# A change to a kernel

A Trainium2 kernel in raw Bass. Each change is traced through the code before it is run; then its result is given, and at the end why.

## The inputs

The reference program's inputs, by name, type and shape:

~~~text
L0_attn_x: float32 [1, 4096, 256]
L0_attn_Wq: float32 [256, 256]
L0_attn_bq: float32 [256]
L0_attn_Wk: float32 [256, 256]
L0_attn_bk: float32 [256]
L0_attn_Wv: float32 [256, 256]
L0_attn_bv: float32 [256]
L0_attn_Wo: float32 [256, 256]
L0_attn_bo: float32 [256]
L0_ffn_w1_w: float32 [1024, 256]
L0_ffn_w1_s: float32 [1024]
L0_ffn_w2_w: float32 [1024, 256]
L0_ffn_w2_s: float32 [1024]
L0_ffn_h1_w: float32 [1024, 1024]
L0_ffn_h1_s: float32 [1024]
L0_ffn_h2_w: float32 [1024, 1024]
L0_ffn_h2_s: float32 [1024]
L0_ffn_w3_w: float32 [256, 1024]
L0_ffn_w3_s: float32 [256]
~~~

## The kernel

This version passes the check below. Parts that the changes do not touch are left out, as marked.

~~~python
import concourse.bass as bass
from concourse import mybir
from contextlib import ExitStack
import numpy as np
F32 = mybir.dt.float32
F32R = mybir.dt.float32r
BF16 = mybir.dt.bfloat16
ACT = mybir.ActivationFunctionType
ALU = mybir.AluOpType
AX = mybir.AxisListType
P = 128
T = 4096
D = 256
DH = D // P
HEADS = 16
HD = D // HEADS
CH = 512
NCH = T // CH
TPC = CH // P
NT = T // P
QUAD = 4
NQUAD = HEADS // QUAD
F = 1024
FK = F // P
VW = HD + 1
VROW = HEADS * VW + (32 - VW)
PARTS = 3
TERMS = [(0, 0), (0, 1), (1, 0), (1, 1), (0, 2), (2, 0)]
SROWS = HD * len(TERMS)
TURN = -1
TURN_LAG = 4
SLACK = 28 * CH
FIRST_AHEAD = 3
RING_R = 4
RING_K = 3
RING_P = 4
MASKED = -1e30
EPS = 1e-5
def project(nc, io, qp_d, kp_d, v_d):
    with ExitStack() as ctx:
        def sb(name, shape, dt=F32):
            return ctx.enter_context(nc.sbuf_tensor("pr_" + name, shape, dt))
        def sem(name):
            return ctx.enter_context(nc.semaphore("pr_" + name))
# ... lines 45 to 61 left out
        main_ps = [ctx.enter_context(nc.psum_tensor(f"pr_main{i}", [P, CH], F32)) for i in range(2)]
        rot_ps = [ctx.enter_context(nc.psum_tensor(f"pr_rot{i}", [P, CH], F32)) for i in range(2)]
        v_ps = [ctx.enter_context(nc.psum_tensor(f"pr_v{i}", [P, 2, D], F32)) for i in range(2)]
# ... lines 65 to 77 left out
        PAIRS = 2 * DH
# ... lines 79 to 86 left out
            def load(u, n):
                act.dma_start(xt[:, u, :, :], io["xT"][n]).then_inc(x_loaded[u], 16)
                act.dma_start(cos[:, u, :], io["cos"][n]).then_inc(tables_loaded[u], 16)
                act.dma_start(sin[:, u, :], io["sin"][n]).then_inc(tables_loaded[u], 16)
# ... lines 91 to 98 left out
        def _(pool):
            nc.gpsimd.memset(vals[:, :, :, :, :], 1.0).then_inc(v_ones, 1)
        @block.tensor
        def _(pe):
            pe.wait_ge(weights_ready, 6)
            with pe.Fori(0, NCH // 2) as it:
                for u in range(2):
                    pe.wait_ge(x_loaded[u], it * 16 + 16)
                    for i, (w, wr) in enumerate(((wq, wqr), (wk, wkr))):
                        for half in range(DH):
                            cols = slice(half * P, (half + 1) * P)
                            pe.wait_ge(pair_taken, it * 2 * PAIRS + PAIRS * u + DH * i + half + 1)
                            for bank, weight in ((main_ps[half], w), (rot_ps[half], wr)):
                                for c in range(DH):
                                    last = nc.tensor.matmul(bank[:, :], weight[:, c, cols], xt[:, u, c, :],
                                                            start=(c == 0), stop=(c == DH - 1))
                            last.then_inc(pair_ready, 1)
                        pe.wait_ge(v_taken, it * 4 + 2 * u + i + 1)
                        for j in range(2):
                            tile = slice((2 * i + j) * P, (2 * i + j + 1) * P)
                            for c in range(DH):
                                last = nc.tensor.matmul(v_ps[i][:, j, :], xt[:, u, c, tile], wv[:, c, :],
                                                        start=(c == 0), stop=(c == DH - 1))
                        last.then_inc(v_ready, 1)
        @block.vector
        def _(dve):
            dve.sem_inc(pair_taken, 2)
            dve.sem_inc(v_taken, 2)
            dve.wait_ge(weights_loaded, 6 * 16)
            nc.vector.tensor_scalar(wq[:, :, :], wq[:, :, :], HD ** -0.5, None, ALU.mult).then_inc(weights_ready, 1)
            nc.vector.tensor_scalar(bias[:, 0:2 * DH], bias[:, 0:2 * DH], HD ** -0.5, None,
                                    ALU.mult).then_inc(weights_ready, 1)
            dve.wait_ge(weights_ready, 2)
            for w, wr in ((wq, wqr), (wk, wkr)):
                src = w[:, :, :].rearrange("p c (h e d) -> p (c h) e d", e=2, d=HD // 2)
                dst = wr[:, :, :].rearrange("p c (h e d) -> p (c h) e d", e=2, d=HD // 2)
                nc.vector.tensor_scalar(dst[:, :, 0, :], src[:, :, 1, :], -1.0, None, ALU.mult).then_inc(weights_ready, 1)
                nc.vector.tensor_copy(dst[:, :, 1, :], src[:, :, 0, :]).then_inc(weights_ready, 1)
            for i in range(2):
                b = bias[:, (2 * i + 1) * DH:(2 * i + 2) * DH]
                nc.vector.tensor_scalar(b, b, sign[:, 0:1], None, ALU.mult).then_inc(step, 1)
            dve.wait_ge(step, 2)
            dve.wait_ge(v_ones, 1)
            with dve.Fori(0, NCH // 2) as it:
                for u in range(2):
                    dve.wait_ge(tables_loaded[u], it * 32 + 32)
                    for i in range(2):
                        for half in range(DH):
# ... lines 147 to 151 left out
                            nc.vector.scalar_tensor_tensor(out=t1[:, :], in0=main_ps[s][:, :], scalar=bias[:, b0:b0 + 1],
                                                           in1=cos[:, u, :], op0=ALU.add, op1=ALU.mult)
                            nc.vector.scalar_tensor_tensor(out=t2[:, :], in0=rot_ps[s][:, :],
                                                           scalar=bias[:, b0 + DH:b0 + DH + 1], in1=sin[:, u, :],
                                                           op0=ALU.add, op1=ALU.mult).then_inc(pair_taken, 1)
                            dve.wait_ge(pair_taken, it * 2 * PAIRS + m + 1 + 2)
                            nc.vector.tensor_tensor(full[:, :], t1[:, :], t2[:, :], ALU.add).then_inc(step, 1)
                            dve.wait_ge(step, steps + 1)
                            dve.wait_ge(parts_stored[s], it * 192 + 48 * (2 * u + i) + 48)
# ... lines 161 to 171 left out
                        for j in range(2):
                            last = nc.vector.tensor_tensor(
                                vals[:, i, j, :, 0:HD], v_ps[i][:, j, :].rearrange("p (h d) -> p h d", d=HD),
                                bv[:, :].rearrange("p (h d) -> p h d", d=HD), ALU.add)
                        last.then_inc(v_taken, 1)
        @block.sync
        def _(sp):
# ... lines 179 to 181 left out
            with sp.Fori(0, NCH // 2) as it:
                for u in range(2):
                    for i, dst in enumerate((qp_d, kp_d)):
                        for half in range(DH):
                            m = PAIRS * u + DH * i + half
# ... lines 187 to 198 left out
def attend_plan():
    blocks = []
    for quad in range(NQUAD):
        blocks += [(quad, c) for c in (range(NCH) if quad % 2 == 0 else reversed(range(NCH)))]
    units = [(n, i, h, s) for n, (_, c) in enumerate(blocks) for i in range(TPC) for h in range(QUAD) for s in range(c + 1)]
    groups = [(n, j) for n, (_, c) in enumerate(blocks) for j in range(TPC * (c + 1))]
    last_unit = {x[0]: k for k, x in enumerate(units)}
    turn_after = {min(k + TURN_LAG, len(units) - 1): n for n, k in last_unit.items()}
    rows = []
    for k, x in enumerate(units):
        rows.append(x)
        if k in turn_after:
            rows.append((turn_after[k], TURN, 0, 0))
    return blocks, rows, groups
def row_width(c, i, s):
    return CH if s < c else (i + 1) * P
def key_start(c, j):
    return max(0, j * P - c * CH)
def rows_before_keys(blocks, rows, groups):
    turn_at = {n: r for r, (n, i, _, _) in enumerate(rows) if i == TURN}
    size = [QUAD * TPC * (c * CH + (TPC + 1) * P // 2) for _, c in blocks]
    total = sum(size)
    before, r, row_cols, key_cols, start = [], 0, 0, 0, 0
    for n, j in groups:
        c = blocks[n][1]
        for h in range(QUAD):
            if (j, h) == (0, 0):
                start = key_cols
            rise = size[n + 1] if n + 1 < NQUAD * NCH else 0
            goal = min(total, start + size[n] + SLACK + (key_cols - start) * rise // size[n])
            while r < len(rows) and (row_cols < goal or rows[r][1] == TURN):
                m, i, _, s = rows[r]
                row_cols += 0 if i == TURN else row_width(blocks[m][1], i, s)
                r += 1
            assert r > turn_at[n]
            before.append(r)
            key_cols += CH - key_start(c, j)
    assert r == len(rows)
    return before
def attend(nc, io, qp_d, kp_d, v_d, max_d, o_d, front, prep):
    blocks, rows, groups = attend_plan()
    before = rows_before_keys(blocks, rows, groups)
    NB = len(blocks)
    NG = len(groups)
    last_row = {n: r for r, (n, i, _, _) in enumerate(rows) if i != TURN}
    turn_at = {n: r for r, (n, i, _, _) in enumerate(rows) if i == TURN}
    last_group = {n: g for g, (n, _) in enumerate(groups)}
    out_after = {min(g + 1, NG - 1): n for n, g in last_group.items()}
    MR = PARTS * QUAD * TPC
    PREP_QUAD = NQUAD - 1
    prep_block = blocks.index((PREP_QUAD, NCH - 1))
    rows_done = min(g for g in range(NG) if before[QUAD * g + QUAD - 1] == len(rows))
    with ExitStack() as ctx:
        def sb(name, shape, dt=F32):
            return ctx.enter_context(nc.sbuf_tensor("at_" + name, shape, dt))
        def sem(name):
            return ctx.enter_context(nc.semaphore("at_" + name))
        qst = [front.qst, sb("q_stack1", [P, NCH, QUAD, CH], BF16)]
        kst = [front.kst, sb("k_stack1", [P, QUAD, T], BF16)]
        vq = [front.vq, sb("values1", [P, NT * QUAD * VW + 32 - VW])]
        probs = sb("probs", [P, RING_P, QUAD, CH])
        outs = sb("outs", [P, 2, CH])
        ident32, mask32 = front.ident32, front.mask32
        ident = sb("ident", [P, P], BF16)
        mask = sb("mask", [P, P], BF16)
        segmax = sb("segmax", [P, 2, QUAD * TPC, NCH])
        negmax = sb("negmax", [P, QUAD * TPC])
        maxrest = sb("maxrest", [P, QUAD * TPC])
        maxparts = sb("maxparts", [P, 2, PARTS, QUAD * TPC], BF16)
        maxrows = sb("maxrows", [MR, 2, P], BF16)
        row_ps = [ctx.enter_context(nc.psum_tensor(f"at_row{i}", [P, CH], F32)) for i in range(RING_R)]
        key_ps = [ctx.enter_context(nc.psum_tensor(f"at_key{i}", [P, CH], F32)) for i in range(RING_K)]
        o_ps = ctx.enter_context(nc.psum_tensor("at_o", [P, CH], F32))
        consts_loaded = sem("consts_loaded")
        consts_ready = sem("consts_ready")
        pad_ready = sem("pad_ready")
        ones_ready = [sem(f"ones_ready{u}") for u in range(2)]
        first_loaded = [sem(f"first_loaded{c}") for c in range(NCH)]
        stacks_loaded = [sem(f"stacks_loaded{q}") for q in range(NQUAD)]
        values_loaded = [sem(f"values_loaded{q}") for q in range(NQUAD)]
        rows_ready = sem("rows_ready")
        rows_taken = sem("rows_taken")
        split = sem("split")
        maxparts_ready = sem("maxparts_ready")
# ... lines 283 to 291 left out
        def _(pool):
            def load(u, quad):
                q_v = qp_d.rearrange("a (q h d) n t -> a q d h n t", q=NQUAD, d=HD)
                k_v = kp_d.rearrange("a (q h d) n t -> a q d h (n t)", q=NQUAD, d=HD)
                for r, (qa, ka) in enumerate(TERMS):
                    part = slice(r * HD, (r + 1) * HD)
                    for h in range(QUAD):
                        pool.dma_start(qst[u][part, :, h, :], q_v[qa, quad, :, h]).then_inc(stacks_loaded[quad], 16)
                    pool.dma_start(kst[u][part, :, :], k_v[ka, quad]).then_inc(stacks_loaded[quad], 16)
            def load_values(u, quad):
                pool.dma_start(vq[u][:, 0:NT * QUAD * VW], v_d[quad].rearrange("p n i e -> p (n i e)")
                               ).then_inc(values_loaded[quad], 16)
            load_values(0, 0)
            for u in range(2):
                nc.gpsimd.memset(vq[u][:, NT * QUAD * VW:], 0.0).then_inc(pad_ready, 1)
                pool.wait_ge(pad_ready, u + 1)
                nc.gpsimd.memset(kst[u][SROWS:SROWS + PARTS, :, :], 1.0).then_inc(ones_ready[u], 1)
                pool.wait_ge(ones_ready[u], 1)
            pool.wait_ge(first_loaded[NCH - 1], 12 * 16)
# ... lines 311 to 320 left out
        def _(sp):
            q_v = qp_d.rearrange("a (q h d) n t -> a q d n h t", q=NQUAD, d=HD)
            k_v = kp_d.rearrange("a (q h d) n t -> a q d n h t", q=NQUAD, d=HD)
            def load_first(c):
                for r, (qa, ka) in enumerate(TERMS):
                    part = slice(r * HD, (r + 1) * HD)
                    sp.dma_start(qst[0][part, c, :, :], q_v[qa, 0, :, c]).then_inc(first_loaded[c], 16)
                    sp.dma_start(kst[0][part, :, c * CH:(c + 1) * CH], k_v[ka, 0, :, c]).then_inc(first_loaded[c], 16)
            def store_max(n):
                u, c = blocks[n][0] % 2, blocks[n][1]
                sp.wait_ge(rows_taken, turn_at[n] + 1)
                sp.dma_start(max_d[n].rearrange("a (r x) -> (a r) x", x=P), maxrows[:, n % 2, :]).then_inc(max_spilled, 16)
                sp.wait_ge(max_spilled, 16 * (n + 1))
                if n >= 4:
                    sp.wait_ge(max_stored[n % 4], 16 * (n // 4))
                sp.dma_start(qst[u][SROWS:SROWS + PARTS, c, :, :].rearrange("a h t -> a (h t)"), max_d[n]
                             ).then_inc(max_stored[n % 4], 16)
            def store_out(n):
                quad, c = blocks[n]
                sp.wait_ge(out_taken, n + 1)
                sp.dma_start(o_d[c, quad, :, :], outs[:, n % 2, :]).then_inc(out_stored[n % 2], 16)
            load_first(0)
            sp.dma_start(ident32[:, :], io["ident"]).then_inc(consts_loaded, 16)
            sp.dma_start(mask32[:, :], io["mask"]).then_inc(consts_loaded, 16)
            for c in range(1, FIRST_AHEAD):
                load_first(c)
            done = 0
            for g in range(NG):
                for h in range(QUAD):
                    for r in range(done, before[QUAD * g + h]):
                        n, i, _, _ = rows[r]
                        if i == TURN:
                            store_max(n)
                            if n + FIRST_AHEAD < NCH:
                                load_first(n + FIRST_AHEAD)
                    done = before[QUAD * g + h]
                if g in out_after:
                    n = out_after[g]
                    store_out(n)
                    if n == prep_block:
                        sp.wait_ge(prep.filled, 1)
                        prep.load_consts(sp)
                    if n == prep_block + 1:
# ... lines 364 to 368 left out
            for i in range(2):
                sp.wait_ge(out_stored[i], 16 * (NB // 2))
        @block.tensor
        def _(pe):
            def row_unit(r):
                n, i, h, s = rows[r]
                if r >= RING_R:
                    pe.wait_ge(rows_taken, r - RING_R + 1)
                bank = row_ps[r % RING_R]
                if i == TURN:
                    pe.wait_ge(maxparts_ready, n + 1)
                    nc.tensor.matmul(bank[0:MR, 0:P], maxparts[:, n % 2, :, :].rearrange("p a r -> p (a r)"), ident[:, :],
                                     start=True, stop=True).then_inc(rows_ready, 1)
                    return
                quad, c = blocks[n]
                u = quad % 2
                w = row_width(c, i, s)
                last = nc.tensor.matmul(bank[:, 0:w], qst[u][0:SROWS, c, h, i * P:(i + 1) * P],
                                        kst[u][0:SROWS, h, s * CH:s * CH + w], start=True, stop=(s < c))
                if s == c:
                    last = nc.tensor.matmul(bank[:, w - P:w], mask[:, :], ident[:, :], start=False, stop=True)
                last.then_inc(rows_ready, 1)
            def key_unit(g, h):
                n, j = groups[g]
                quad, c = blocks[n]
                u = quad % 2
                m = QUAD * g + h
                q0 = key_start(c, j)
                if m >= RING_K:
                    pe.wait_ge(probs_ready, m - RING_K + 1)
                bank = key_ps[m % RING_K]
                last = nc.tensor.matmul(bank[:, q0:CH], kst[u][0:SROWS + PARTS, h, j * P:(j + 1) * P],
                                        qst[u][0:SROWS + PARTS, c, h, q0:CH], start=True, stop=(j < TPC * c))
                if j >= TPC * c:
                    last = nc.tensor.matmul(bank[:, q0:q0 + P], ident[:, :], mask[:, :], start=False, stop=True)
                last.then_inc(keys_ready, 1)
            def values(g):
                n, j = groups[g]
                quad, c = blocks[n]
                u = quad % 2
                q0 = key_start(c, j)
                if j == 0 and n > 0:
                    pe.wait_ge(out_taken, n)
                if j == 0 and n % NCH == 0:
                    pe.wait_ge(values_loaded[quad], 16)
                pe.wait_ge(probs_ready, QUAD * (g + 1))
                for h in range(QUAD):
                    at = j * QUAD * VW + h * VW
                    last = nc.tensor.matmul(o_ps[32 * h:32 * h + 32, q0:CH], vq[u][:, at:at + 32],
                                            probs[:, g % RING_P, h, q0:CH], start=(j == 0), stop=(g == last_group[n]))
                last.then_inc(probs_used, 1)
            pe.wait_ge(consts_ready, 2)
            pe.wait_ge(pad_ready, 2)
            done = 0
            for g, (n, j) in enumerate(groups):
                for h in range(QUAD):
                    for r in range(done, before[QUAD * g + h]):
                        m, i, head, s = rows[r]
                        if (i, head, s) == (0, 0, 0):
                            quad, c = blocks[m]
                            if quad == 0:
                                pe.wait_ge(first_loaded[c], 12 * 16)
# ... lines 431 to 433 left out
                    done = before[QUAD * g + h]
                    if j == 0 and h == 0:
                        if n % NCH == 0 and n < 2 * NCH:
                            pe.wait_ge(ones_ready[n // NCH], 1)
                        pe.wait_ge(max_stored[n % 4], 16 * (n // 4 + 1))
                    key_unit(g, h)
                if g > 0:
                    values(g - 1)
                i = g - rows_done - 4
                if i == 0:
                    pe.wait_ge(rows_taken, len(rows))
                if 0 <= i < TPC:
                    prep.project(pe, 0, i, row_ps[i // 2])
                if i == 12:
                    prep.turn(pe, 0, row_ps)
            values(NG - 1)
        @block.vector
        def _(dve):
            def segment(r):
                n, i, h, s = rows[r]
                w = row_width(blocks[n][1], i, s)
                dve.wait_ge(rows_ready, r + 1)
                nc.vector.tensor_reduce(segmax[:, n % 2, h * TPC + i, s:s + 1], row_ps[r % RING_R][:, 0:w],
                                        op=ALU.max, axis=AX.X).then_inc(rows_taken, 1)
            def finish(n):
                c = blocks[n][1]
                dve.wait_ge(rows_taken, last_row[n] + 1)
                nc.vector.tensor_reduce(negmax[:, :], segmax[:, n % 2, :, 0:c + 1], op=ALU.max, axis=AX.X, negate=True
                                        ).then_inc(split, 1)
                dve.wait_ge(split, 4 * n + 1)
                nc.vector.tensor_copy(maxparts[:, n % 2, 0, :], negmax[:, :]).then_inc(split, 1)
                dve.wait_ge(split, 4 * n + 2)
                nc.vector.tensor_tensor(maxrest[:, :], negmax[:, :], maxparts[:, n % 2, 0, :], ALU.subtract).then_inc(split, 1)
                dve.wait_ge(split, 4 * n + 3)
                nc.vector.tensor_copy(maxparts[:, n % 2, 1, :], maxrest[:, :]).then_inc(split, 1)
                dve.wait_ge(split, 4 * n + 4)
                nc.vector.tensor_tensor(maxparts[:, n % 2, 2, :], maxrest[:, :], maxparts[:, n % 2, 1, :], ALU.subtract
                                        ).then_inc(maxparts_ready, 1)
            def take_turn(r):
                n = rows[r][0]
                dve.wait_ge(rows_ready, r + 1)
                if n >= 2:
                    dve.wait_ge(max_spilled, 16 * (n - 1))
                nc.vector.tensor_copy(maxrows[:, n % 2, :], row_ps[r % RING_R][0:MR, 0:P]).then_inc(rows_taken, 1)
            dve.wait_ge(consts_loaded, 32)
            nc.vector.tensor_copy(ident[:, :], ident32[:, :]).then_inc(consts_ready, 1)
            nc.vector.tensor_copy(mask[:, :], mask32[:, :]).then_inc(consts_ready, 1)
            for r, (n, i, _, _) in enumerate(rows):
                if i == TURN:
                    take_turn(r)
                else:
                    segment(r)
                    if r == last_row[n]:
                        finish(n)
                        if n == NB - 2:
                            prep.invert_den(dve, 0)
            prep.scale(dve, 0)
            dve.wait_ge(prep.filled, 2)
            dve.wait_ge(prep.consts_loaded, prep.CONSTS)
            prep.norm(dve, 0, row_ps)
            for i, (high, low) in enumerate((front.w1, front.w2)):
                dve.wait_ge(prep.w_loaded[i], 16)
                split_weight(dve, high[:, :, :], low[:, :, :], front.w_raw[i][:, :, :], prep.w_split, 2 * i)
                if i == 0:
                    prep.split_x1t(dve, 0, row_ps)
        @block.scalar
        def _(act):
            def take_out(n):
                act.wait_ge(probs_used, last_group[n] + 1)
                if n >= 2:
                    act.wait_ge(out_stored[n % 2], 16 * (n // 2))
                nc.scalar.activation(outs[:, n % 2, :], o_ps[:, :], ACT.Copy).then_inc(out_taken, 1)
            for g, (n, j) in enumerate(groups):
                q0 = key_start(blocks[n][1], j)
                if g >= RING_P:
                    act.wait_ge(probs_used, g - RING_P + 1)
# ... lines 510 to 516 left out
class Front:
    def __init__(self, nc, ctx):
        W = DH * F
        STACK = NCH * QUAD * CH // 2
        VALUES = (NT * QUAD * VW + 32 - VW + 7) // 8 * 8
        X1T = 2 * DH * CH
        SMALL = 2 * P + 4 * FK + D + 64
        base = -(-nc.sbuf_base // 32) * 32
        ctx.enter_context(nc.sbuf_tensor("fr_words", [P, 2 * STACK + VALUES + 2 * X1T + SMALL], F32))
        def place(name, at, shape, dt=F32):
            return nc.alloc_sbuf_tensor_at("fr_" + name, shape, dt, offset=base + 4 * at)
        def sem(name):
            return ctx.enter_context(nc.semaphore("fr_" + name))
        self.qst = place("q_stack", 0, [P, NCH, QUAD, CH], BF16)
        self.kst = place("k_stack", STACK, [P, QUAD, T], BF16)
        self.vq = place("values", 2 * STACK, [P, NT * QUAD * VW + 32 - VW])
        self.w1 = [place(f"w1_{a}", k * W, [P, DH, F], F32R) for k, a in enumerate("hl")]
        self.w2 = [place(f"w2_{a}", (2 + k) * W, [P, DH, F], F32R) for k, a in enumerate("hl")]
        self.w_raw = [place("w1_raw", W, [P, DH, F]), place("w2_raw", 3 * W, [P, DH, F])]
        at = 4 * W
        self.o = place("o", at, [P, 2, NQUAD, CH])
        self.x = place("x", at + 2 * NQUAD * CH, [P, 2, TPC, D])
        self.recip = place("recip", at + 2 * NQUAD * CH + 2 * TPC * D, [P, NQUAD, CH])
        self.x1 = place("x1", 2 * STACK, [P, TPC, D])
        self.wo = place("wo", 2 * STACK + TPC * D, [P, NQUAD, D])
        self.h2w_high = place("h2w_h", 0, [P, FK, F], F32R)
        self.h2w_raw = place("h2w_raw", FK * F, [P, FK, F])
        self.h2w_low = place("h2w_l", FK * F, [P, FK, F], F32R)
        at = 2 * STACK + VALUES
        self.x1t = [place(f"x1t{u}", at + u * X1T, [P, 2, DH, CH], F32R) for u in range(2)]
        self.h2f = [place("h2f_a", at, [P, FK // 2, CH]), place("h2f_b", 2 * STACK, [P, FK // 2, CH])]
        at += 2 * X1T
        self.ident32 = place("ident32", at, [P, P])
        self.mask32 = place("mask32", at + P, [P, P])
        at += 2 * P
        self.s1, self.s2, self.hs = [place(n, at + k * FK, [P, FK]) for k, n in enumerate(("s1", "s2", "hs"))]
        at += 4 * FK
        self.bo = place("bo", at, [P, D])
        at += D
        self.stats = place("stats", at, [P, TPC, 6])
        self.mv = place("mv", at + 24, [P, TPC, 2])
        self.var = place("var", at + 32, [P, TPC])
        self.power = place("power", at + 40, [P, TPC])
        self.rstd = place("rstd", at + 48, [P, TPC])
        self.h2w_loaded = sem("h2w_loaded")
        self.h2w_split = sem("h2w_split")
        self.h2_loaded = sem("h2_loaded")
def split_weight(dve, high, low, raw, split, done):
    dve.tensor_copy(high, raw).then_inc(split, 1)
    dve.wait_ge(split, done + 1)
    dve.tensor_tensor(low, raw, high.bitcast(F32), ALU.subtract).then_inc(split, 1)
class Prepare:
    def __init__(self, nc, ctx, io, front, o_d, x1_d, den_d):
        def sem(name):
            return ctx.enter_context(nc.semaphore("pp_" + name))
        self.nc, self.io, self.front = nc, io, front
        self.o_d, self.x1_d, self.den_d = o_d, x1_d, den_d
        self.den = ctx.enter_context(nc.sbuf_tensor("pp_den", [P, 2, HEADS * CH // P], F32))
        self.filled = sem("filled")
        self.consts_loaded = sem("consts_loaded")
        self.w_loaded = [sem(f"w{i}_loaded") for i in range(2)]
        self.w_split = sem("w_split")
# ... lines 579 to 595 left out
    def fill(self, pool):
        front = self.front
        self.nc.gpsimd.memset(front.wo[:, :, :], 0.0).then_inc(self.filled, 1)
        pool.wait_ge(self.filled, 1)
        self.nc.gpsimd.memset(front.power[:, :], -0.5).then_inc(self.filled, 1)
        pool.wait_ge(self.filled, 2)
    def load_consts(self, queue):
        front, io = self.front, self.io
        for i, name in enumerate(("w1T", "w2T")):
            queue.dma_start(front.w_raw[i][:, :, :], io[name].rearrange("(c p) f -> p c f", p=P)).then_inc(self.w_loaded[i], 16)
        queue.dma_start(front.bo[:, :], io["bo"].partition_broadcast(P)).then_inc(self.consts_loaded, 16)
        for dst, src in ((front.s1, "s1"), (front.s2, "s2"), (front.hs, "hs1")):
            queue.dma_start(dst[:, :], io[src]).then_inc(self.consts_loaded, 16)
        for h in range(QUAD):
            queue.dma_start(front.wo[32 * h:32 * h + HD, :, :],
                            io["WoT"].rearrange("(q h d) o -> h d q o", q=NQUAD, d=HD)[h]).then_inc(self.consts_loaded, 16)
    CONSTS = 16 * (4 + QUAD)
    def load(self, queue, n):
        u, c = n % 2, NCH - 1 - n
        queue.dma_start(self.den[:, u, :], self.o_d[c].rearrange("q (h e) t -> q h e t", e=32)[:, :, HD, :]
                        .rearrange("q h (a b) -> q h a b", b=HEADS * CH // P)).then_inc(self.den_loaded[u], 16)
        queue.dma_start(self.front.o[:, u, :, :], self.o_d[c].rearrange("q p t -> p q t")).then_inc(self.o_loaded[u], 16)
        queue.dma_start(self.front.x[:, u, :, :], self.io["x"].rearrange("(n i p) d -> n p i d", i=TPC, p=P)[c]
                        ).then_inc(self.x_loaded[u], 16)
    def spread(self, queue, n):
        queue.wait_ge(self.den_ready, n + 1)
        queue.dma_start(self.den_d[n].rearrange("q h (a b) -> (q h a) b", b=HEADS * CH // P), self.den[:, n % 2, :]
                        ).then_inc(self.den_stored, 16)
        queue.wait_ge(self.den_stored, 16 * (n + 1))
        if n > 0:
            queue.wait_ge(self.y_ready, NQUAD * n)
        for h in range(QUAD):
            queue.dma_start(self.front.recip[32 * h:32 * h + 32, :, :], self.den_d[n, :, h, :].partition_broadcast(32)
                            ).then_inc(self.recip_loaded, 16)
    def store_x1(self, queue, n):
        queue.wait_ge(self.x1_ready, TPC * (n + 1))
        queue.dma_start(self.x1_d[n], self.front.x1[:, :, :]).then_inc(self.x1_stored, 16)
    def inverse_root(self, pool, n):
        pool.wait_ge(self.var_ready, n + 1)
        self.nc.gpsimd.tensor_tensor(self.front.rstd[:, :], self.front.var[:, :], self.front.power[:, :], ALU.pow
                                     ).then_inc(self.rstd_ready, 1)
    def project(self, pe, n, i, bank):
        tile = slice(i * P, (i + 1) * P)
        pe.wait_ge(self.y_ready, NQUAD * (n + 1))
        for q in range(NQUAD):
            last = self.nc.tensor.matmul(bank[:, (i % 2) * D:(i % 2 + 1) * D], self.front.o[:, n % 2, q, tile],
                                         self.front.wo[:, q, :], start=(q == 0), stop=(q == NQUAD - 1))
        if i % 2:
            last.then_inc(self.proj_ready, 1)
    def turn(self, pe, n, banks):
        pe.wait_ge(self.x1_ready, TPC * (n + 1))
        for c in range(DH):
            for i in range(TPC):
                last = self.nc.tensor.transpose(banks[c][:, i * P:(i + 1) * P], self.front.x1[:, i, c * P:(c + 1) * P],
                                                self.front.ident32[:, :])
            last.then_inc(self.turned, 1)
    def invert_den(self, dve, n):
        dve.wait_ge(self.den_loaded[n % 2], 16 * (n // 2 + 1))
        self.nc.vector.reciprocal(self.den[:, n % 2, :], self.den[:, n % 2, :]).then_inc(self.den_ready, 1)
    def scale(self, dve, n):
        dve.wait_ge(self.o_loaded[n % 2], 16 * (n // 2 + 1))
        dve.wait_ge(self.recip_loaded, 16 * QUAD * (n + 1))
        o = self.front.o
        for q in range(NQUAD):
            self.nc.vector.tensor_tensor(o[:, n % 2, q, :], o[:, n % 2, q, :], self.front.recip[:, q, :], ALU.mult
                                         ).then_inc(self.y_ready, 1)
    NORM = 4
    def norm(self, dve, n, banks):
        nc, front, u = self.nc, self.front, n % 2
# ... lines 665 to 669 left out
        for i in range(TPC):
            if i % 2 == 0:
                dve.wait_ge(self.proj_ready, 2 * n + i // 2 + 1)
            last = nc.vector.tensor_tensor(x1[:, i, :], banks[i // 2][:, (i % 2) * D:(i % 2 + 1) * D], front.bo[:, :], ALU.add)
        last.then_inc(self.step, 1)
        dve.wait_ge(self.step, n * self.NORM + 1)
        nc.vector.tensor_tensor(x1[:, :, :], x1[:, :, :], front.x[:, u, :, :], ALU.add).then_inc(self.step, 1)
        dve.wait_ge(self.step, n * self.NORM + 2)
        for i in range(TPC):
# ... lines 679 to 685 left out
        dve.wait_ge(self.step, n * self.NORM + 4)
        nc.vector.tensor_scalar(front.var[:, :], mv[:, :, 1], EPS, None, ALU.add).then_inc(self.var_ready, 1)
        dve.wait_ge(self.rstd_ready, n + 1)
        for i in range(TPC):
            nc.vector.tensor_scalar(x1[:, i, :], x1[:, i, :], mv[:, i, 0:1], front.rstd[:, i:i + 1],
                                    ALU.subtract, ALU.mult).then_inc(self.x1_ready, 1)
    def split_x1t(self, dve, n, banks):
        x1t = self.front.x1t[n % 2]
        for c in range(DH):
            dve.wait_ge(self.turned, n * DH + (c + 1))
            self.nc.vector.tensor_copy(x1t[:, 0, c, :], banks[c][:, :]).then_inc(self.x1t_high, 1)
            dve.wait_ge(self.x1t_high, n * DH + (c + 1))
            self.nc.vector.tensor_tensor(x1t[:, 1, c, :], banks[c][:, :], x1t[:, 0, c, :].bitcast(F32), ALU.subtract
                                         ).then_inc(self.x1t_ready, 1)
def widen(nc, io, h2_d, front, prep):
    with ExitStack() as ctx:
        def sb(name, shape, dt=F32):
            return ctx.enter_context(nc.sbuf_tensor("wi_" + name, shape, dt))
        def sem(name):
            return ctx.enter_context(nc.semaphore("wi_" + name))
        h1w_at = -(-nc.sbuf_base // 32) * 32
        sb("h1w", [P, 2, FK, F])
        h1w = [nc.alloc_sbuf_tensor_at(f"wi_h1w_{a}", [P, FK, F], F32R, offset=h1w_at + 4 * k * FK * F) for k, a in enumerate("hl")]
        h1w_raw = nc.alloc_sbuf_tensor_at("wi_h1w_raw", [P, FK, F], F32, offset=h1w_at + 4 * FK * F)
        silu = sb("silu", [P, 2, CH])
# ... lines 711 to 713 left out
        fb = [ctx.enter_context(nc.psum_tensor(f"wi_f{i}", [P, CH], F32)) for i in range(4)]
        pb = [ctx.enter_context(nc.psum_tensor(f"wi_p{i}", [P, CH], F32)) for i in range(2)]
# ... lines 716 to 727 left out
        def _(pool):
            for n in range(1, NCH):
                prep.inverse_root(pool, n)
# ... lines 731 to 756 left out
        def _(pe):
            def product(bank, w, moving, count, cols):
                m = 0
                for c in range(count):
                    for a, b in ((0, 0), (0, 1), (1, 0)):
                        last = nc.tensor.matmul(bank[:, :], w[a][:, c, cols], moving(b, c),
                                                start=(m == 0), stop=(m == 3 * count - 1))
                        m += 1
                return last
# ... lines 766 to 793 left out
        def _(act):
            for k in range(FK):
                act.dma_start(h1w_raw[:, :, k * P:(k + 1) * P],
                              io["h1T"].rearrange("(c p) f -> p c f", p=P)[:, :, k * P:(k + 1) * P]).then_inc(h1w_loaded[k], 16)
            act.wait_ge(prep.consts_loaded, prep.CONSTS)
            for n in range(NCH):
                for k in range(FK):
# ... lines 801 to 811 left out
            def split_h1w(k):
                cols = slice(k * P, (k + 1) * P)
                dve.wait_ge(h1w_loaded[k], 16)
                split_weight(dve, h1w[0][:, :, cols], h1w[1][:, :, cols], h1w_raw[:, :, cols], h1w_split, 2 * k)
# ... lines 816 to 843 left out
def narrow(nc, io, x1_d, h2_d, out, front):
    with ExitStack() as ctx:
        def sb(name, shape, dt=F32):
            return ctx.enter_context(nc.sbuf_tensor("na_" + name, shape, dt))
        def sem(name):
            return ctx.enter_context(nc.semaphore("na_" + name))
# ... lines 850 to 867 left out
        hb = [ctx.enter_context(nc.psum_tensor(f"na_h{i}", [P, CH], F32)) for i in range(4)]
        yb = [ctx.enter_context(nc.psum_tensor(f"na_y{i}", [P, CH], F32)) for i in range(2)]
        consts_loaded = sem("consts_loaded")
        w3_loaded = sem("w3_loaded")
        weight_split = sem("weight_split")
# ... lines 873 to 889 left out
        NORM = 3
        block = ctx.enter_context(nc.Block())
        def chunks(engine, body):
            with engine.Fori(0, NCH // 2 - 1) as it:
                for u in range(2):
                    body(it * 2 + u, u, True, True)
            body(NCH - 2, 0, True, False)
            body(NCH - 1, 1, False, False)
        def h2_count(m, u):
            return (m + (2 - u)) * 16
        @block.gpsimd
        def _(pool):
            nc.gpsimd.memset(power[:, :], -0.5).then_inc(power_ready, 1)
            pool.wait_ge(power_ready, 1)
            with pool.Fori(0, NCH) as n:
                pool.wait_ge(var_ready, n + 1)
                nc.gpsimd.tensor_tensor(rstd[:, :], var[:, :], power[:, :], ALU.pow).then_inc(rstd_ready, 1)
        @block.sync
        def _(sp):
            sp.dma_start(hs[:, :], io["hs2"]).then_inc(consts_loaded, 16)
            sp.dma_start(s3[:, :], io["s3"].partition_broadcast(P)).then_inc(consts_loaded, 16)
            def load_h2(n, u):
                for b in range(2):
                    sp.dma_start(h2f[u][b][:, :, :], h2_d[n][:, b * FK // 2:(b + 1) * FK // 2, :]).then_inc(h2_loaded[u], 16)
# ... lines 914 to 927 left out
            sp.wait_ge(out_stored, 16 * (NCH + 1))
        @block.tensor
        def _(pe):
            pe.wait_ge(front.h2w_split, 2 * FK)
            pe.sem_inc(y_ready, 2)
            pe.sem_inc(hid_ready, FK)
            def body(n, u, prepare, fetch):
                for k in range(FK):
# ... lines 936 to 938 left out
                    for c in range(FK):
                        if k == 0:
                            pe.wait_ge(h2_ready, n * FK + (c + 1))
                        for a, b in ((0, 0), (0, 1), (1, 0)):
                            last = nc.tensor.matmul(hb[k % 4][:, :], h2w[a][:, c, cols], h2[b][:, c, :],
                                                    start=(m == 0), stop=(m == 3 * FK - 1))
                            m += 1
                    last.then_inc(hid_ready, 1)
                pe.wait_ge(weight_split, 2)
                for i in range(TPC):
                    tile = slice(i * P, (i + 1) * P)
                    m = 0
                    for c in range(FK):
                        if i == 0:
                            pe.wait_ge(h3_ready, n * FK + (c + 1 + 2))
                        for a, b in ((0, 0), (0, 1), (1, 0)):
                            last = nc.tensor.matmul(yb[i // 2][:, (i % 2) * D:(i % 2 + 1) * D], h3[b][:, c, tile],
                                                    w3[a][:, c, :], start=(m == 0), stop=(m == 3 * FK - 1))
                            m += 1
# ... lines 958 to 961 left out
        def _(act):
            act.dma_start(w3_raw[:, :, :], io["w3T"].rearrange("(c p) o -> p c o", p=P)).then_inc(w3_loaded, 16)
            act.sem_inc(hid_taken, 4)
            act.wait_ge(consts_loaded, 32)
            def body(n, u, prepare, fetch):
                for k in range(FK):
                    act.wait_ge(hid_ready, n * FK + (k + 1 + FK))
                    act.wait_ge(h3_ready, n * FK + (k + 1))
                    nc.scalar.activation(h3f[:, k % 2, :], hb[k % 4][:, :], ACT.Gelu, scale=hs[:, k:k + 1]
                                         ).then_inc(hid_taken, 1)
            chunks(act, body)
        @block.vector
        def _(dve):
            dve.sem_inc(h3_ready, 2)
            def split_h2(m, u):
                dve.wait_ge(h2_loaded[u], h2_count(m, u))
                dve.wait_ge(hid_ready, m * FK + FK)
                for k in range(FK):
                    nc.vector.tensor_copy(h2[0][:, k, :], h2f[u][k // 4][:, k % 4, :]).then_inc(h2_high, 1)
                    dve.wait_ge(h2_high, m * FK + (k + 1))
                    nc.vector.tensor_tensor(h2[1][:, k, :], h2f[u][k // 4][:, k % 4, :], h2[0][:, k, :].bitcast(F32),
                                            ALU.subtract).then_inc(h2_ready, 1)
            def body(n, u, prepare, fetch):
# ... lines 985 to 1001 left out
                dve.wait_ge(step, n * NORM + 1)
                nc.vector.tensor_tensor(y[:, :, :], y[:, :, :], x1[:, :, :], ALU.add).then_inc(y_scaled, 1)
                dve.wait_ge(y_scaled, n + 1)
                for i in range(TPC):
# ... lines 1006 to 1009 left out
                for i in range(TPC):
                    last = nc.vector.bn_aggr(mv[:, i, :], stats[:, i, :])
                last.then_inc(step, 1)
                dve.wait_ge(step, n * NORM + 3)
                nc.vector.tensor_scalar(var[:, :], mv[:, :, 1], EPS, None, ALU.add).then_inc(var_ready, 1)
                dve.wait_ge(rstd_ready, n + 1)
                for i in range(TPC):
                    nc.vector.tensor_scalar(y[:, i, :], y[:, i, :], mv[:, i, 0:1], rstd[:, i:i + 1],
                                            ALU.subtract, ALU.mult).then_inc(out_ready, 1)
            split_h2(0, 0)
            dve.wait_ge(consts_loaded, 32)
            dve.wait_ge(w3_loaded, 16)
            split_weight(dve, w3[0][:, :, :], w3[1][:, :, :], w3_raw[:, :, :], weight_split, 0)
            chunks(dve, body)
_SHAPES = {
    "x": [T, D], "xT": [NCH, P, DH, CH], "cos": [NCH, P, CH], "sin": [NCH, P, CH],
    "WqT": [D, D], "WkT": [D, D], "WvT": [D, D], "WoT": [D, D],
    "bias": [P, 4 * DH], "sign": [P, 1], "bv": [D], "bo": [D],
    "ident": [P, P], "mask": [P, P],
    "w1T": [D, F], "w2T": [D, F], "h1T": [F, F], "h2T": [F, F], "w3T": [F, D],
    "s1": [P, FK], "s2": [P, FK], "hs1": [P, FK], "hs2": [P, FK], "s3": [D],
}
def build(nc, io, out):
    qp_d = nc.dram_tensor("q_parts", [PARTS, D, NCH, CH], BF16, kind="Internal").ap()
    kp_d = nc.dram_tensor("k_parts", [PARTS, D, NCH, CH], BF16, kind="Internal").ap()
    v_d = nc.dram_tensor("values", [NQUAD, P, NCH, TPC, QUAD * VW], F32, kind="Internal").ap()
    max_d = nc.dram_tensor("maxima", [NQUAD * NCH, PARTS, QUAD * CH], BF16, kind="Internal").ap()
    o_d = nc.dram_tensor("outputs", [NCH, NQUAD, P, CH], F32, kind="Internal").ap()
    x1_d = nc.dram_tensor("x1", [NCH, P, TPC, D], F32, kind="Internal").ap()
    h2_d = nc.dram_tensor("hidden2", [NCH, P, FK, CH], F32, kind="Internal").ap()
    den_d = nc.dram_tensor("denominators", [NCH, NQUAD, QUAD, CH], F32, kind="Internal").ap()
    with ExitStack() as ctx:
        front = Front(nc, ctx)
        prep = Prepare(nc, ctx, io, front, o_d, x1_d, den_d)
        project(nc, io, qp_d, kp_d, v_d)
        attend(nc, io, qp_d, kp_d, v_d, max_d, o_d, front, prep)
        widen(nc, io, h2_d, front, prep)
        narrow(nc, io, x1_d, h2_d, out, front)
def shape_constants():
    theta = np.float32(2500.0) ** (np.float32(-2.0) * np.arange(HD // 2, dtype=np.float32) / np.float32(HD))
    angle = np.arange(1, T + 1, dtype=np.float32)[None, :] * np.tile(theta, P // (HD // 2))[:, None]
    tables = {k: f(angle).astype(np.float32).reshape(P, NCH, CH).transpose(1, 0, 2)
              for k, f in (("cos", np.cos), ("sin", np.sin))}
    p = np.arange(P)
    return dict(
        tables,
        sign=np.where(p % HD < HD // 2, -1.0, 1.0).astype(np.float32)[:, None],
        ident=np.eye(P, dtype=np.float32),
        mask=np.where(p[:, None] > p[None, :], MASKED, 0.0).astype(np.float32),
    )
def kernel(**inputs):
    import concourse.bacc as bacc
    from concourse.bass_utils import run_bass_kernel_spmd
    a = {k: np.asarray(v) for k, v in inputs.items()}
    x = a["L0_attn_x"].reshape(T, D)
    def exchanged(b):
        return b.reshape(HEADS, 2, HD // 2)[:, ::-1].reshape(D)
    def columns(v):
        return v.reshape(-1, P).T
    arrays = dict(
        shape_constants(),
        x=x,
        xT=x.reshape(NCH, CH, DH, P).transpose(0, 3, 2, 1),
        bias=np.concatenate([columns(v) for b in ("L0_attn_bq", "L0_attn_bk") for v in (a[b], exchanged(a[b]))], axis=1),
        bv=a["L0_attn_bv"], bo=a["L0_attn_bo"],
        WqT=a["L0_attn_Wq"].T, WkT=a["L0_attn_Wk"].T, WvT=a["L0_attn_Wv"].T, WoT=a["L0_attn_Wo"].T,
        w1T=a["L0_ffn_w1_w"].T, w2T=a["L0_ffn_w2_w"].T, h1T=a["L0_ffn_h1_w"].T, h2T=a["L0_ffn_h2_w"].T,
        w3T=a["L0_ffn_w3_w"].T, s1=columns(a["L0_ffn_w1_s"]), s2=columns(a["L0_ffn_w2_s"]),
        hs1=columns(a["L0_ffn_h1_s"]), hs2=columns(a["L0_ffn_h2_s"]), s3=a["L0_ffn_w3_s"],
    )
    arrays = {"in_" + k: np.ascontiguousarray(v) for k, v in arrays.items()}
    nc = bacc.Bacc("TRN2", target_bir_lowering=False, num_devices=1)
    io = {k: nc.dram_tensor("in_" + k, s, F32, kind="ExternalInput").ap() for k, s in _SHAPES.items()}
    out = nc.dram_tensor("out", [T, D], F32, kind="ExternalOutput").ap()
    build(nc, io, out)
    result = run_bass_kernel_spmd(nc, [arrays], core_ids=[0])
    return result.results[0]["out"].reshape(1, T, D)
~~~

## The check

Each version is built for the chip and then run in the instruction-level simulator with its race detector on. The run must end, and the outputs must be finite and agree with the reference within bounds. A version can fail by a data race, a semaphore race, a deadlock, NaN or inf, wrong values, a read of memory that it has not written, or a refusal by the build. The simulator fills memory that was never written with NaN and refuses most reads of bytes that still belong to an earlier tile.

## Change 1, to the kernel above

~~~diff
--- before.py
+++ after.py
@@ -261,6 +261,8 @@
         ident32, mask32 = front.ident32, front.mask32
         ident = sb("ident", [P, P], BF16)
         mask = sb("mask", [P, P], BF16)
+        causal = sb("causal", [P, CH])
+        masked = sb("masked", [P, CH])
         segmax = sb("segmax", [P, 2, QUAD * TPC, NCH])
         negmax = sb("negmax", [P, QUAD * TPC])
         maxrest = sb("maxrest", [P, QUAD * TPC])
@@ -384,9 +386,7 @@
                 u = quad % 2
                 w = row_width(c, i, s)
                 last = nc.tensor.matmul(bank[:, 0:w], qst[u][0:SROWS, c, h, i * P:(i + 1) * P],
-                                        kst[u][0:SROWS, h, s * CH:s * CH + w], start=True, stop=(s < c))
-                if s == c:
-                    last = nc.tensor.matmul(bank[:, w - P:w], mask[:, :], ident[:, :], start=False, stop=True)
+                                        kst[u][0:SROWS, h, s * CH:s * CH + w], start=True, stop=True)
                 last.then_inc(rows_ready, 1)
             def key_unit(g, h):
                 n, j = groups[g]
@@ -453,6 +453,11 @@
                 n, i, h, s = rows[r]
                 w = row_width(blocks[n][1], i, s)
                 dve.wait_ge(rows_ready, r + 1)
+                if s == blocks[n][1]:
+                    nc.vector.tensor_tensor_reduce(out=masked[:, 0:w], in0=row_ps[r % RING_R][:, 0:w], in1=causal[:, CH - w:CH],
+                                                   scale=1.0, scalar=MASKED, op0=ALU.add, op1=ALU.max,
+                                                   accum_out=segmax[:, n % 2, h * TPC + i, s:s + 1]).then_inc(rows_taken, 1)
+                    return
                 nc.vector.tensor_reduce(segmax[:, n % 2, h * TPC + i, s:s + 1], row_ps[r % RING_R][:, 0:w],
                                         op=ALU.max, axis=AX.X).then_inc(rows_taken, 1)
             def finish(n):
~~~

### Trace

1. The hunks.
   - Hunk 1 adds `causal` and `masked`, each `[P, CH]` F32, 2048 bytes per partition, in `attend`.
   - Hunk 2, in `row_unit`, drops the `mask`/`ident` matmul for `s == c` and sets `stop=True`. It touches the four `row_ps` banks and `rows_ready`.
   - Hunk 3, in `segment`, handles `s == c` with one `tensor_tensor_reduce`. It reads `row_ps` and `causal`, writes `masked` and a `segmax` column, increments `rows_taken`, then returns.

2. Does hunk 1 still fit in SBUF?
   - The front block has 2*8192 + 2192 + 2*2048 + 608 = 23280 words, 93120 bytes. `pp_den` adds 512.
   - `attend` before the change: `q_stack1` 32768, `k_stack1` 32768, `values1` 8764, `probs` 32768, `outs` 4096, `ident` and `mask` 512, `segmax` 1024, `negmax` and `maxrest` 128, `maxparts` 192, `maxrows` 512. That makes 113532.
   - The sum is 207164, and 4096 more gives 211260. The Trainium skill's SBUF page leaves about 208 KiB usable, 212992 bytes, so 1732 bytes remain before any base offset or padding. The printed sizes show no overflow.

3. Hunk 2, the matmul group. Row 0 is (n=0, i=0, h=0, s=0) with c=0 and w=128. One matmul writes `bank[:, 0:128]` with start and stop set, and `last.then_inc(rows_ready, 1)` follows it. Off-diagonal rows, such as s=3 with c=7 and w=512, already had stop true only for the final matmul at `s == c`; their old expression `stop=(s < c)` was true, so they do not change. A diagonal row with c=7, i=3 has w=512 and likewise one matmul. There is still one increment per row. No wait belonged to the removed matmul alone: `consts_ready` still guards the `ident` and `mask` uses in `key_unit`.

4. Hunk 3, counts and banks. `rows_taken` rises once per row on either path, thanks to the `return`. Row 4 on TensorE waits for `rows_taken >= 1` before reusing bank 0, and the last unit of a block still meets `finish`'s wait for `last_row[n] + 1`, because `return` leaves only `segment`. The bank is read after `rows_ready >= r + 1`. The counts agree with the ring of four.

5. Are the operands legal? `in0` is PSUM and `in1` is SBUF, so there is only one PSUM tensor input, which the Trainium skill's PSUM page allows for VectorE. Both inputs are `[128, w]`. For w=128 the slice is `causal[:, 384:512]`, and for w=512 it is `causal[:, 0:512]`; both stay inside the tensor. `masked[:, 0:w]` and the `[P, 1]` output match too. Everything starts at partition 0, so no quadrant differs.

6. Who writes `causal` before that first read? By its use, it would need zeros in columns 0 to 383 and a triangle in the last 128. The constants arrive through `sp.dma_start(ident32[:, :], io["ident"])` and `sp.dma_start(mask32[:, :], io["mask"])`. VectorE then makes only `ident` and `mask` through two `tensor_copy` instructions, each incrementing `consts_ready`. Neither `_SHAPES` nor `shape_constants` gains an entry. The name `causal` is created by hunk 1, so a left-out line unchanged by the diff cannot fill it under that name; the three hunks contain one read and no write. The read finds bytes that `attend` never wrote.

7. Could those bytes hold something from an earlier phase? By the sizes above, `causal` begins about 205308 bytes past the start of the front block (93632 + 111676). `project` allocates after the front block and `pp_den`, and some of its SBUF list is left out. Its visible buffers are much smaller than the roughly 111 KB needed to reach that place. The likely content is thus the simulator's NaN fill; leftover data would not be a causal mask either. Row 0 of block 0 is diagonal, so this is met on VectorE's first segment and on every schedule.

8. The remaining place is `masked`. In block 0 every unit is diagonal, so rows 0 and 1 both write `masked[:, 0:128]` with no wait on row 0's completion between them; `rows_ready >= 2` does not supply one. Nothing reads `masked`. Whether the detector objects to these two same-engine writes is open, but it comes after row 0's bad read.

9. Weighing: the space total and semaphore counts hold, and the repeated writes to `masked` are only a possible fault. The unfilled `causal` is certain, and is read by the first diagonal instruction. So the forecast is a read of memory that was never written.

Verdict before the run: it reads memory that it has not written, or goes out of bounds (chance of passing: 2 in 100).

### Result

The version read memory that it had not written, or went out of bounds.

~~~text
RuntimeError: Attempt to read data for sbuf tensor at_causal (id: 64) accessed memory that's uninitialized
~~~

## Trying a fix

Step 6 found it: `at_causal` in the message is the `causal` of hunk 1, which `segment` reads and nothing writes. The repair loads it as a host constant before the first segment, and orders the `masked` writes that step 8 left open.

~~~diff
--- before.py
+++ after.py
@@ -345,4 +345,5 @@
             sp.dma_start(ident32[:, :], io["ident"]).then_inc(consts_loaded, 16)
             sp.dma_start(mask32[:, :], io["mask"]).then_inc(consts_loaded, 16)
+            sp.dma_start(causal[:, :], io["causal"]).then_inc(consts_loaded, 16)
             for c in range(1, FIRST_AHEAD):
                 load_first(c)
@@ -455,4 +456,6 @@
                 dve.wait_ge(rows_ready, r + 1)
                 if s == blocks[n][1]:
+                    if r > 0:
+                        dve.wait_ge(rows_taken, r)
                     nc.vector.tensor_tensor_reduce(out=masked[:, 0:w], in0=row_ps[r % RING_R][:, 0:w], in1=causal[:, CH - w:CH],
                                                    scale=1.0, scalar=MASKED, op0=ALU.add, op1=ALU.max,
@@ -481,5 +484,5 @@
                     dve.wait_ge(max_spilled, 16 * (n - 1))
                 nc.vector.tensor_copy(maxrows[:, n % 2, :], row_ps[r % RING_R][0:MR, 0:P]).then_inc(rows_taken, 1)
-            dve.wait_ge(consts_loaded, 32)
+            dve.wait_ge(consts_loaded, 48)
             nc.vector.tensor_copy(ident[:, :], ident32[:, :]).then_inc(consts_ready, 1)
             nc.vector.tensor_copy(mask[:, :], mask32[:, :]).then_inc(consts_ready, 1)
@@ -1031,5 +1034,5 @@
     "WqT": [D, D], "WkT": [D, D], "WvT": [D, D], "WoT": [D, D],
     "bias": [P, 4 * DH], "sign": [P, 1], "bv": [D], "bo": [D],
-    "ident": [P, P], "mask": [P, P],
+    "ident": [P, P], "mask": [P, P], "causal": [P, CH],
     "w1T": [D, F], "w2T": [D, F], "h1T": [F, F], "h2T": [F, F], "w3T": [F, D],
     "s1": [P, FK], "s2": [P, FK], "hs1": [P, FK], "hs2": [P, FK], "s3": [D],
@@ -1062,4 +1065,5 @@
         ident=np.eye(P, dtype=np.float32),
         mask=np.where(p[:, None] > p[None, :], MASKED, 0.0).astype(np.float32),
+        causal=np.where(np.arange(CH)[None, :] - (CH - P) > p[:, None], MASKED, 0.0).astype(np.float32),
     )
 def kernel(**inputs):
~~~

All 512 columns of `causal` are loaded, and VectorE waits for 48, the sum of three loads. Columns 384 to 511 mask keys above the query, as the removed matmul did. Waiting for `rows_taken >= r` cannot deadlock, since VectorE has already issued those r increments. SBUF is unchanged. The remaining risks are a left-out wait on `consts_loaded` and how `tensor_tensor_reduce` uses `scale` and `scalar`; both look smaller than the closed fault. Chance of passing: 84 in 100.

The patched version passed the check.

The run confirms that the patched version passes the check; it was not run on a chip. Loading `causal` and waiting for 48 cures the fault, and the reduction that the change introduced stays. The `rows_taken` wait was not tested alone, so its need is unproven. It is wider than the `masked` writes require, since it also holds a diagonal row behind a preceding off-diagonal one.

## Why change 1 failed

The deciding rule comes from the check: a VectorE read of SBUF memory that was never written is refused. Before the change, the diagonal mask came from `mask` and `ident`, whose loads and copies TensorE waited for through `consts_ready`. A new operand inherits none of that order; it needs its own writer and something, here a wait, that orders that write before the read.

By the code, a chip would add leftover bytes to the diagonal scores before taking the maximum, with no causal mask, so the maxima would depend on old SBUF contents. NaN or large values there could spoil the output (not run).

The trace in hindsight. The forecast before the first run was right. Step 6 decided it: one new name, one read, no write. One clause of step 3 is false: it says that off-diagonal rows had stop true only for the final matmul at `s == c`. An off-diagonal row has one matmul, and `stop=(s < c)` was already true on it, as the rest of that sentence says; the step's conclusion stands. Step 7 rested on left-out lines of `project` when it judged that earlier buffers do not reach `causal`; the message settles that the bytes were uninitialized. Step 8's doubt about repeated writes to `masked` stays open, because the patched version orders them by a wait, and the run without that wait stopped at row 0's read of `causal`, before a second write. Step 2's space finding is supported, since the first run reached a read and the patched version passed.

To carry over. When a change adds a newly named SBUF operand, find the instructions that write the bytes it reads and what orders those writes before the first read, here a wait. Where the writer is a load of a host constant, as here, trace it back to the host array and its input shape entry too.
